# A change to a kernel

A Trainium2 kernel in raw Bass. Each change is traced through the code before it is run; then its result is given, and at the end why.

## The inputs

The reference program's inputs, by name, type and shape:

~~~text
x: float32 [64, 128, 128]
adj: float32 [64, 128, 128]
nodemask: float32 [64, 128]
L0_gnn_W: float32 [128, 128]
L0_gnn_a: float32 [4, 64]
L1_gnn_eps: float32 [1]
L1_gnn_W1: float32 [128, 256]
L1_gnn_b1: float32 [256]
L1_gnn_W2: float32 [256, 128]
L1_gnn_b2: float32 [128]
L2_gnn_weight: float32 [128, 128]
L2_gnn_bias: float32 [128]
L3_gnn_weight: float32 [5, 128, 128]
L3_gnn_w_ih: float32 [384, 128]
L3_gnn_w_hh: float32 [384, 128]
L3_gnn_b_ih: float32 [384]
L3_gnn_b_hh: float32 [384]
~~~

## The kernel

This version passes the check below. Parts that the changes do not touch are left out, as marked.

~~~python
from contextlib import ExitStack
import concourse.bass as bass
from concourse import mybir
from concourse.alu_op_type import AluOpType as ALU
ACT = mybir.ActivationFunctionType
AXIS = mybir.AxisListType
F32 = mybir.dt.float32
F16 = mybir.dt.float16
BF16 = mybir.dt.bfloat16
I32 = mybir.dt.int32
GRAPHS, NODES, DIM = 64, 128, 128
HEADS = 4
HEAD_DIM = DIM // HEADS
HIDDEN = 256
GRU_STEPS = 5
GATES = 3
GROUP = 4
GROUPS = GRAPHS // GROUP
COLS = GROUP * NODES
STREAMS = 2
PAIRS = GROUPS // STREAMS
BANKS = 4
SLOTS = STREAMS * GRU_STEPS
LOOP_FROM = 2
EPS = 1e-5
SLOPE = 0.2
MASKED = -(2.0 ** 120)
LO_ROW = 32
SCALE_EXP = 12
SCORE_EXP = 7
LEAST = 2.0 ** -60
def mm(nc, out, lhsT, rhs, start=True, stop=True):
    return nc.tensor.matmul(out, lhsT, rhs, start=start, stop=stop)
def build(nc, io):
    with ExitStack() as ctx:
        def sb(name, shape, dt=F32):
            return ctx.enter_context(nc.sbuf_tensor(name, shape, dt))
        t = {}
        t["x"] = sb("x_all", [128, GRAPHS, DIM])
        t["edges"] = sb("edges", [128, GRAPHS, NODES], F16)
        t["h0T"] = sb("h0T", [128, GRAPHS, NODES])
        t["ident"] = sb("ident", [128, 128])
        t["ident16"] = sb("ident16", [128, 128], F16)
# ... lines 44 to 55 left out
        t["gru_w"] = sb("gru_w", [128, 2, GRU_STEPS + 1, GATES * DIM], F16)
        t["gates_b"] = sb("gates_b", [128, 9])
        t["mask"] = sb("mask", [128, GRAPHS])
        psum = ctx.enter_context(nc.psum_tensor("psum", [128, STREAMS, BANKS, 512], F32))
        prologue(nc, io, t, psum)
        first_layers(nc, io, t, psum)
        gru_layer(nc, io, t, psum)
B_R, B_Z, B_NZ, B_IN, B_HN, UNSCALE, N_UNSCALE, SCALE, E_UNSCALE = range(9)
def prologue(nc, io, t, psum):
    with ExitStack() as ctx:
        def sb(name, shape, dt=F32):
            return ctx.enter_context(nc.sbuf_tensor(name, shape, dt))
        def sem(name):
            return ctx.enter_context(nc.semaphore(name))
# ... lines 70 to 89 left out
        turned = sem("weights_transposed")
# ... lines 91 to 96 left out
        P = psum[:, :, :, :].rearrange("p s b c -> p (s b) c")
# ... lines 98 to 119 left out
        @block.sync
        def _(sp):
            for out, in_ in loads:
                sp.dma_start(out, in_).then_inc(loaded, 16)
            with nc.allow_non_contiguous_dma(reason="bias vectors of 256 or 384 numbers, one per partition"):
                for out, in_ in columns:
                    sp.dma_start(out, in_).then_inc(loaded, 16)
        @block.gpsimd
        def _(pool):
            for k, eye in enumerate((t["ident"], t["ident16"], t["identb"])):
                pool.memset(eye[:, :], 0.0).then_inc(glink, 1)
                pool.wait_ge(glink, k + 1)
                pool.affine_select(out=eye[:, :], in_=eye[:, :], compare_op=ALU.not_equal, fill=1.0, base=0,
                                   pattern=[[-1, 128]], channel_multiplier=1).then_inc(made, 1)
            pool.memset(ones[:, :], 1.0).then_inc(made, 1)
            links = 3
            for pick, row in ((t["pick_i"], 0), (t["pick_j"], HEADS)):
                pool.memset(pick[:, :, :], 0.0).then_inc(glink, 1)
                links += 1
                for part in (0, LO_ROW):
                    pool.wait_ge(glink, links)
                    pool.affine_select(out=pick[:, :, :], in_=pick[:, :, :], compare_op=ALU.not_equal, fill=1.0,
                                       base=-(row + part), pattern=[[-1, HEADS], [0, 128]],
                                       channel_multiplier=1).then_inc(glink, 1)
                    links += 1
        @block.tensor
        def _(pe):
            pe.wait_ge(made, 4)
            pe.wait_ge(loaded, all_loaded)
            sources = [gw[:, l, :] for l in range(GRU_STEPS)] + [wi[:, k, :] for k in range(GATES)] + \
                      [wh[:, k, :] for k in range(GATES)]
            for k, src in enumerate(sources):
                nc.tensor.transpose(P[:, k // 4, k % 4 * 128:(k % 4 + 1) * 128], src, t["ident"][:, :])
            nc.tensor.transpose(P[:, 2, 384:384 + GRAPHS], nm[:, :], t["ident"][0:64, 0:64]).then_inc(turned, 1)
            pe.wait_ge(kept, 1)
            for l in range(GRU_STEPS):
                last = mm(nc, P[:, 3 + l, 0:GATES * DIM], gwT[:, l, :], wiT[:, :])
            last.then_inc(fused, 1)
            pe.wait_ge(maxed, 1)
            nc.tensor.transpose(P[0:1, 0, 0:128], top[:, 0:1], t["ident"][:, :])
            nc.tensor.transpose(P[0:1, 0, 128:256], top[:, 1:2], t["ident"][:, :]).then_inc(scale_step, 1)
            pe.wait_ge(maxed, 2)
            mm(nc, P[:, 1, 0:2], ones[:, :], top1[:, 0:2]).then_inc(scale_step, 1)
        @block.vector
        def _(dve):
# ... lines 165 to 182 left out
            linked(v.tensor_copy(gb[:, B_IN:B_IN + 1], bi[:, 2:3]))
            dve.wait_ge(turned, 1)
            v.tensor_copy(gwT[:, 0:4, :], P[:, 0, :].rearrange("p (l e) -> p l e", l=4))
            v.tensor_copy(gwT[:, 4, :], P[:, 1, 0:128])
# ... lines 187 to 193 left out
            v.tensor_reduce(top[:, 0:1], gf[:, :, :].rearrange("p l c -> p (l c)"), AXIS.X, ALU.max,
                            apply_absolute_value=True).then_inc(maxed, 1)
            dve.wait_ge(scale_step, 1)
            linked(v.tensor_reduce(top1[:, 2:4], P[0:1, 0, 0:256].rearrange("p (k c) -> p k c", k=2), AXIS.X, ALU.max))
            v.tensor_scalar(top1[:, 0:2], top1[:, 2:4], LEAST, None, ALU.max).then_inc(maxed, 1)
            dve.wait_ge(scale_step, 2)
            for k, (exp, scale, unscale) in enumerate(((SCALE_EXP, gb[:, SCALE:SCALE + 1], gb[:, UNSCALE:UNSCALE + 1]),
# ... lines 201 to 216 left out
def first_layers(nc, io, t, psum):
    with ExitStack() as ctx:
        def one(name, shape, dt=F32):
            return ctx.enter_context(nc.sbuf_tensor(name, shape, dt))
        def two(name, shape, dt=F32):
            return [one(f"{name}{s}", shape, dt) for s in range(2)]
        def sem(name):
            return ctx.enter_context(nc.semaphore(name))
        LAYERS = range(4)
# ... lines 226 to 249 left out
        passed = {e: sem(f"{e}_passed") for e in ("vector", "scalar", "gpsimd")}
# ... lines 251 to 282 left out
        z_psum = [sem(f"z_psum{n}") for n in range(2)]
        z_ready = [sem(f"z_ready{n}") for n in range(2)]
# ... lines 285 to 290 left out
        B_LATE, B_TURN, B_HW, B_WIDE = 4, 5, 6, 7
        P = psum[:, :, :, :].rearrange("p s b c -> p (s b) c")
        BACKS = 4
        class Group:
            def __init__(self, p, q, back):
                self.p, self.q, self.back = p, q, back
                self.number = p * 2 + (q - back)
# ... lines 298 to 314 left out
        def slots(eng, slot):
            def one_slot(p, q):
                def at(back):
                    group = Group(p, q, back)
                    return group if group.exists else None
                slot(at)
            for p in range(LOOP_FROM):
                for q in range(2):
                    one_slot(p, q)
            with eng.Fori(LOOP_FROM, GROUPS // 2) as p:
                for q in range(2):
                    one_slot(p, q)
            for q in range(BACKS - 1):
                one_slot(GROUPS // 2, q)
# ... lines 329 to 340 left out
        def _(sp):
            def load(p, first):
                for q in range(2):
                    group = Group(p, q, 0)
                    if not first:
                        sp.wait_ge(x_loaded[q], 16 * p)
                    sp.dma_start(xs(group), io["x"][group.all].rearrange("g n d -> n g d")).then_inc(x_loaded[q], 16)
                    if not first:
                        sp.wait_ge(adjT_psum, group.before(2).count)
                        sp.wait_ge(gone_ready, group.before(2).count)
                        sp.wait_ge(edges_ready, group.before(2).count)
                    sp.dma_start(adj[q][:, :, :], io["adj"][group.all].rearrange("g n m -> n g m"))\
                        .then_inc(adj_loaded[q], 16)
            load(0, True)
            with sp.Fori(1, GROUPS // 2) as p:
                load(p, False)
        @block.gpsimd
        def _(pool):
            wait_apart = apart(pool, "gpsimd")
            def add_self(group):
                pool.wait_ge(adjT_ready, group.count)
                if group.before(2).exists:
                    pool.wait_ge(z_psum[0], group.before(2).count)
                pool.tensor_tensor(adjT1[group.odd][:, :, :], adjT[group.odd][:, :, :],
                                   t["self_eye"][:, :].unsqueeze(1).to_broadcast([128, GROUP, 128]), ALU.add)\
                    .then_inc(adjT1_ready, 1)
            def bias(group, n, b):
                wait_apart(y_ready[n + 1], group.count)
                pool.tensor_tensor(xs(group), xs(group), b[:, :].unsqueeze(1).to_broadcast([128, GROUP, DIM]), ALU.add)\
                    .then_inc(biased[n], 1)
            def less_max(group, g):
                pool.wait_ge(max_done, group.graph_count(g))
                pool.tensor_tensor(prob[:, g, :, :], prob[:, g, :, :],
                                   top[:, g, :].unsqueeze(2).to_broadcast([128, HEADS, NODES]),
                                   ALU.subtract).then_inc(shifted, 1)
            def add_attended(group):
                wait_apart(att_done, group.count)
                pool.tensor_tensor(xs(group), xs(group), att[:, :, :, :].rearrange("p g h d -> p g (h d)"), ALU.add)\
                    .then_inc(x_attended, 1)
            def slot(at):
                if at(1):
                    add_self(at(1))
                if at(2):
                    bias(at(2), 1, t["b3"])
                if at(0):
                    less_max(at(0), 0)
                    less_max(at(0), 1)
                    less_max(at(0), 2)
                if at(1):
                    bias(at(1), 0, t["b2"])
                if at(0):
                    less_max(at(0), 3)
                    add_attended(at(0))
            pool.memset(eps_col[:, :], EPS).then_inc(constants, 1)
            for s in range(2):
                pool.memset(hW[s][:, :, :, HEAD_DIM:], 1.0).then_inc(constants, 1)
            pool.wait_ge(constants, 3)
            slots(pool, slot)
# ... lines 399 to 402 left out
                    last = nc.tensor.transpose(P[:, bank, g * 128:(g + 1) * 128], src[:, g, :], t["ident"][:, :])
# ... lines 404 to 438 left out
                    last = nc.tensor.transpose(P[:, g, h * 128:(h + 1) * 128], prob[:, g, h, :], t["ident"][:, :])
# ... lines 440 to 448 left out
            def neighbours(group, n, bank, near, signal):
                pe.wait_ge(y_ready[n + 1], group.count)
                pe.wait_ge(signal, group.count)
                if n == 1:
                    wait_users(pe, (h0T_kept, group.before(1)))
                for g in range(GROUP):
                    last = mm(nc, P[:, bank, g * 128:(g + 1) * 128], y[n + 1][:, g, :], near[:, g, :])
                last.then_inc(z_psum[n], 1)
# ... lines 457 to 481 left out
            def slot(at):
                if at(1):
                    turn_prob(at(1), 2)
                if at(2):
                    out_0(at(2))
                if at(0):
                    turn_y0(at(0))
                if at(1):
                    turn_prob(at(1), 3)
                    for g in range(GROUP):
                        attend(at(1), g)
                if at(0):
                    score_terms(at(0))
                if at(1):
                    turn_adj(at(1))
                if at(3):
                    turn_y3(at(3))
                if at(0):
                    scores(at(0), 0)
                    scores(at(0), 1)
                    scores(at(0), 2)
                if at(2):
                    neighbours(at(2), 1, B_LATE, adjT[at(2).odd], adjT_ready)
                if at(0):
                    scores(at(0), 3)
                    project(at(0))
                if at(2):
                    out_1(at(2))
                if at(1):
                    neighbours(at(1), 0, B_TURN, adjT1[at(1).odd], adjT1_ready)
                if at(0):
                    turn_prob(at(0), 0)
                if at(1):
                    hidden(at(1), 0, B_WIDE)
                    hidden(at(1), 1, B_TURN)
                if at(0):
                    turn_prob(at(0), 1)
            pe.wait_ge(constants, 3)
            slots(pe, slot)
        @block.scalar
        def _(act):
            a = nc.scalar
            wait_apart = apart(act, "scalar")
            def rstd_of(group, n):
                act.wait_ge(var_ready[n], group.count)
                a.activation(log_var[n][:, :], mean_var[n][:, :, 1], ACT.Ln, bias=eps_col[:, 0:1]).then_inc(log_done[n], 1)
                act.wait_ge(log_done[n], group.count)
                a.activation(rstd[n][:, :], log_var[n][:, :], ACT.Exp, scale=-0.5).then_inc(rstd_ready[n], 1)
            def normalise(group, n):
                wait_apart(shift_ready[n], group.count)
# ... lines 532 to 535 left out
            def keep_hT(group):
                act.wait_ge(yT_psum, group.count)
                if group.before(1).exists:
                    act.wait_ge(e_psum, group.before(1).count)
                    act.wait_ge(hW_psum, group.before(1).count)
                a.activation(hT[:, :], P[:, B_TURN, :], ACT.Relu).then_inc(hT_ready, 1)
            def keep_e(group):
                act.wait_ge(e_psum, group.count)
                if group.before(2).exists:
                    act.wait_ge(score_ready, group.before(2).graph_count(GROUP - 1))
                a.copy(e_parts[group.odd][:, :], P[:, B_WIDE, :]).then_inc(e_hi, 1)
            def keep_hW(group):
                act.wait_ge(hW_psum, group.count)
                if group.before(2).exists:
                    act.wait_ge(att_psum, group.before(2).count)
                a.copy(hW[group.odd][:, :, :, 0:HEAD_DIM],
                       P[:, B_HW, :].rearrange("p (g h d) -> p g h d", g=GROUP, h=HEADS)).then_inc(hW_ready, 1)
            def keep_adjT(group):
                act.wait_ge(adjT_psum, group.count)
                if group.before(2).exists:
                    act.wait_ge(z_psum[1], group.before(2).count)
                a.copy(flat(adjT[group.odd][:, :, :]), P[:, B_TURN, :]).then_inc(adjT_ready, 1)
            def slope(group, g):
                act.wait_ge(score_ready, group.graph_count(g))
                a.activation(prob[:, g, :, :].rearrange("p h m -> p (h m)"), P[:, g, :], ACT.Copy, scale=SLOPE)\
                    .then_inc(sloped, 1)
            def exponential(group, g):
                act.wait_ge(shifted, group.graph_count(g))
                a.activation(prob[:, g, :, :], prob[:, g, :, :], ACT.Exp, scale=t["gates_b"][:, E_UNSCALE:E_UNSCALE + 1])\
                    .then_inc(exp_done, 1)
            def keep_probT(group, g):
                act.wait_ge(probT_psum, group.graph_count(g))
                a.copy(probT[:, g, :, :].rearrange("p h n -> p (h n)"), P[:, g, :]).then_inc(probT_act, 1)
            def keep_z(group, n, bank):
                act.wait_ge(z_psum[n], group.count)
                a.copy(flat(zT[n][:, :, :]), P[:, bank, :]).then_inc(z_ready[n], 1)
            def keep_hidden(group, k, bank):
                act.wait_ge(hid_psum[k], group.count)
                a.activation(hid[:, k, :], P[:, bank, :], ACT.Relu, bias=t["b1"][:, k:k + 1]).then_inc(hid_ready[k], 1)
            def slot(at):
                if at(1):
                    exponential(at(1), 1)
# ... lines 578 to 619 left out
            act.preload_act_table_set("natural_log_exp_and_others")
            act.wait_ge(constants, 3)
            slots(act, slot)
        @block.vector
        def _(dve):
            v = nc.vector
            wait_apart = apart(dve, "vector")
            def moments(group, n, signal, count):
                wait_apart(signal, count)
# ... lines 629 to 655 left out
                v.tensor_scalar(t["edges"][:, group.all, :], adj[group.odd][:, :, :], 0.0, None, ALU.not_equal)\
                    .then_inc(edges_ready, 1)
            def keep_e_lo(group):
                dve.wait_ge(e_hi, group.count)
                v.tensor_tensor(e_parts[group.odd][LO_ROW:2 * LO_ROW, :], P[LO_ROW:2 * LO_ROW, B_WIDE, :],
                                e_parts[group.odd][LO_ROW:2 * LO_ROW, :], ALU.subtract).then_inc(e_lo, 1)
            def leaky(group, g):
                row = prob[:, g, :, :].rearrange("p h m -> p (h m)")
# ... lines 664 to 671 left out
            def divide(group):
# ... lines 673 to 676 left out
                v.tensor_tensor(att[:, :, :, :], sums[:, :, :, 0:HEAD_DIM],
                                rsum[:, :, :].unsqueeze(3).to_broadcast([128, GROUP, HEADS, HEAD_DIM]),
                                ALU.mult).then_inc(att_done, 1)
            def add_out(group, n, bank):
                dve.wait_ge(out_psum[n], group.count)
                dve.wait_ge(biased[n], group.count)
                v.tensor_tensor(xs(group), P[:, bank, :].rearrange("p (g d) -> p g d", g=GROUP), xs(group), ALU.add)\
                    .then_inc(x_added[n], 1)
            def keep_h0T(group):
                dve.wait_ge(h0T_psum, group.count)
                v.tensor_copy(t["h0T"][:, group.all, :], P[:, B_LATE, :].rearrange("p (g n) -> p g n", g=GROUP))\
                    .then_inc(h0T_kept, 1)
            def slot(at):
                if at(1):
                    row_max(at(1), 2)
# ... lines 692 to 734 left out
            slots(dve, slot)
def gru_layer(nc, io, t, psum):
    with ExitStack() as ctx:
        def pair(name, shape, dt=F32):
            return [ctx.enter_context(nc.sbuf_tensor(f"{name}{s}", shape, dt)) for s in range(STREAMS)]
        def sem(name):
            return ctx.enter_context(nc.semaphore(name))
        h = pair("h", [128, COLS])
        hp = pair("h_parts", [128, 2, COLS], F16)
        hn = pair("h_nodes", [128, 2, GROUP, DIM], F16)
        tp = pair("t_parts", [128, 2, COLS], F16)
        r = pair("r", [128, COLS])
        z = pair("z", [128, COLS])
        zc = pair("zc", [128, COLS])
        zh = pair("zh", [128, COLS])
        cand = pair("cand", [128, COLS])
        new = pair("new", [128, COLS])
        out = pair("out", [128, GROUP, DIM])
        hi_ready = sem("hi_ready")
        lo_ready = sem("lo_ready")
        turned = sem("turned")
        nodes_ready = sem("nodes_ready")
        t_psum = sem("t_psum")
        t_hi = sem("t_hi")
        t_lo = sem("t_lo")
        r_psum = sem("r_psum")
        z_psum = sem("z_psum_gru")
        n_psum = sem("n_psum")
        r_ready = sem("r_ready")
        z_ready = sem("z_ready_gru")
        zc_ready = sem("zc_ready")
        zh_ready = sem("zh_ready")
        gated = sem("gated")
        summed = sem("summed")
        cand_ready = sem("cand_ready")
        mixed = sem("mixed")
        h_ready = sem("h_ready")
        back_psum = sem("back_psum")
        out_ready = sem("out_ready")
        stored = [sem(f"stored{s}") for s in range(STREAMS)]
        R, Z, N, T = range(BANKS)
        LAST = SLOTS - STREAMS
        gb = t["gates_b"]
        def col(i):
            return gb[:, i:i + 1]
        def at(p, k):
            return (p - 1, k + SLOTS) if k < 0 else (p + 1, k - SLOTS) if k >= SLOTS else (p, k)
        def nth(p, k):
            return p * SLOTS + (k + 1)
        def group_nth(p, s):
            return p * STREAMS + (s + 1)
        def group(p, s):
            return bass.ds(p * (STREAMS * GROUP) + s * GROUP, GROUP)
        def by_graph(x):
            return x.rearrange("p (g n) -> p g n", g=GROUP)
        def h_in(p, k):
            return t["h0T"][:, group(p, k), :] if k < STREAMS else by_graph(h[k % 2][:, :])
        def pairs(eng, pair_of_slots):
            pair_of_slots(0, False, True)
            with eng.Fori(1, PAIRS - 1) as p:
                pair_of_slots(p, True, True)
            pair_of_slots(PAIRS - 1, True, False)
        block = ctx.enter_context(nc.Block())
        @block.tensor
        def _(pe):
            def gate(bank, which, step, parts, terms, start=False, stop=False):
                for n, (w, m) in enumerate(terms):
                    last = mm(nc, bank, t["gru_w"][:, w, step, which * DIM:(which + 1) * DIM], parts[:, m, :],
                              start and n == 0, stop and n == len(terms) - 1)
                return last
            HI, LO = [(0, 0), (1, 0)], [(0, 1)]
            def back(p, s):
                pe.wait_ge(h_ready, nth(p, LAST + s))
                for g in range(GROUP):
                    last = nc.tensor.transpose(psum[:, s, N, g * 128:(g + 1) * 128], h[s][:, g * 128:(g + 1) * 128],
                                               t["ident"][:, :])
                last.then_inc(back_psum, 1)
            def slot(p, k, before):
                s, step = k % 2, k // 2
                bank = [psum[:, s, b, :] for b in range(BANKS)]
                turn = bank[T].bitcast(F16).rearrange("p (m g c) -> p m g c", m=2, g=GROUP)
                if k < STREAMS and before:
                    back(p - 1, s)
                pe.wait_ge(hi_ready, nth(p, k))
                for g in range(GROUP):
                    nc.tensor.transpose(turn[:, 0, g, :], hp[s][:, 0, g * 128:(g + 1) * 128], t["ident16"][:, :])
                gate(bank[R], 0, GRU_STEPS, hp[s], HI, start=True)
                pe.wait_ge(lo_ready, nth(p, k))
                for g in range(GROUP):
                    last = nc.tensor.transpose(turn[:, 1, g, :], hp[s][:, 1, g * 128:(g + 1) * 128], t["ident16"][:, :])
                last.then_inc(turned, 1)
                gate(bank[R], 0, GRU_STEPS, hp[s], LO)
                gate(bank[Z], 1, GRU_STEPS, hp[s], HI + LO, start=True)
                pe.wait_ge(nodes_ready, nth(p, k))
                for g in range(GROUP):
                    for m in range(2):
                        last = mm(nc, bank[T][:, g * 128:(g + 1) * 128], hn[s][:, m, g, :],
                                  t["edges"][:, p * (STREAMS * GROUP) + (s * GROUP + g), :], m == 0, m == 1)
                last.then_inc(t_psum, 1)
                if k < STREAMS and before:
                    pe.wait_ge(out_ready, group_nth(p - 1, s))
                gate(bank[N], 2, GRU_STEPS, hp[s], HI + LO, start=True, stop=True)
                pe.wait_ge(t_hi, nth(p, k))
                gate(bank[R], 0, step, tp[s], HI)
                gate(bank[Z], 1, step, tp[s], HI[:1])
                pe.wait_ge(t_lo, nth(p, k))
                gate(bank[R], 0, step, tp[s], LO, stop=True).then_inc(r_psum, 1)
                gate(bank[Z], 1, step, tp[s], HI[1:] + LO, stop=True).then_inc(z_psum, 1)
                gate(bank[T], 2, step, tp[s], HI + LO, start=True, stop=True).then_inc(n_psum, 1)
            def pair_of_slots(p, before, after):
                for k in range(SLOTS):
                    slot(p, k, before)
            pairs(pe, pair_of_slots)
            for s in range(STREAMS):
                back(PAIRS - 1, s)
        @block.scalar
        def _(act):
            def candidate(p, k):
                act.wait_ge(summed, nth(p, k))
                nc.scalar.activation(cand[k % 2][:, :], new[k % 2][:, :], ACT.Tanh, bias=col(B_IN), scale=col(UNSCALE))\
                    .then_inc(cand_ready, 1)
            def pair_of_slots(p, before, after):
                for k in range(SLOTS):
                    s = k % 2
                    if k or before:
                        candidate(*at(p, k - 1))
                    act.wait_ge(t_psum, nth(p, k))
                    nc.scalar.copy(tp[s][:, 0, :], psum[:, s, T, :]).then_inc(t_hi, 1)
                    act.wait_ge(r_psum, nth(p, k))
                    nc.scalar.activation(r[s][:, :], psum[:, s, R, :], ACT.Sigmoid, bias=col(B_R), scale=col(UNSCALE))\
                        .then_inc(r_ready, 1)
                    act.wait_ge(z_psum, nth(p, k))
                    nc.scalar.activation(z[s][:, :], psum[:, s, Z, :], ACT.Sigmoid, bias=col(B_Z), scale=col(UNSCALE))\
                        .then_inc(z_ready, 1)
                    nc.scalar.activation(zc[s][:, :], psum[:, s, Z, :], ACT.Sigmoid, bias=col(B_NZ),
                                         scale=col(N_UNSCALE)).then_inc(zc_ready, 1)
            act.preload_act_table_set("sigmoid_and_others")
            pairs(act, pair_of_slots)
            candidate(PAIRS - 1, SLOTS - 1)
        @block.gpsimd
        def _(pool):
            with pool.Fori(0, PAIRS) as p:
                for k in range(SLOTS):
                    s = k % 2
                    pool.wait_ge(z_ready, nth(p, k))
                    pool.tensor_tensor(by_graph(zh[s][:, :]), by_graph(z[s][:, :]), h_in(p, k), ALU.mult)\
                        .then_inc(zh_ready, 1)
                    pool.wait_ge(mixed, nth(p, k))
                    pool.wait_ge(zh_ready, nth(p, k))
                    pool.tensor_tensor(h[s][:, :], cand[s][:, :], zh[s][:, :], ALU.add).then_inc(h_ready, 1)
        @block.vector
        def _(dve):
            v = nc.vector
            def split_hi(p, k):
                hi = hp[k % 2][:, 0, :]
                if k < STREAMS:
                    v.tensor_copy(by_graph(hi), h_in(p, k)).then_inc(hi_ready, 1)
                else:
                    dve.wait_ge(mixed, nth(p, k - STREAMS))
                    dve.wait_ge(zh_ready, nth(p, k - STREAMS))
                    v.tensor_tensor(hi, cand[k % 2][:, :], zh[k % 2][:, :], ALU.add).then_inc(hi_ready, 1)
            def split_lo(p, k):
                if k >= STREAMS:
                    dve.wait_ge(h_ready, nth(p, k - STREAMS))
                dve.wait_ge(hi_ready, nth(p, k))
                v.tensor_tensor(by_graph(hp[k % 2][:, 1, :]), h_in(p, k), by_graph(hp[k % 2][:, 0, :]), ALU.subtract)\
                    .then_inc(lo_ready, 1)
            def add_input(p, k):
                s = k % 2
                dve.wait_ge(gated, nth(p, k))
                dve.wait_ge(n_psum, nth(p, k))
                v.tensor_tensor(new[s][:, :], psum[:, s, T, :], r[s][:, :], ALU.add).then_inc(summed, 1)
            def mix(p, k):
                s = k % 2
                dve.wait_ge(cand_ready, nth(p, k))
                dve.wait_ge(zc_ready, nth(p, k))
                v.tensor_tensor(cand[s][:, :], cand[s][:, :], zc[s][:, :], ALU.mult).then_inc(mixed, 1)
            def finish(p, s):
                dve.wait_ge(back_psum, group_nth(p, s))
                dve.wait_ge(stored[s], 16 * p + 16)
                for g in range(GROUP):
                    graph = p * (STREAMS * GROUP) + (s * GROUP + g)
                    last = v.scalar_tensor_tensor(out[s][:, g, :], psum[:, s, N, g * 128:(g + 1) * 128],
                                                  t["mask"][:, bass.ds(graph, 1)], t["x"][:, graph, :],
                                                  ALU.mult, ALU.add)
                last.then_inc(out_ready, 1)
            def pair_of_slots(p, before, after):
                for k in range(SLOTS):
                    s = k % 2
                    tail = k > 0 or before
                    if tail:
                        add_input(*at(p, k - 1))
                    dve.wait_ge(turned, nth(p, k))
                    v.tensor_copy(hn[s][:, :, :, :].rearrange("p m g c -> p (m g c)"), psum[:, s, T, :].bitcast(F16))\
                        .then_inc(nodes_ready, 1)
                    if k < STREAMS and before:
                        finish(p - 1, s)
                    if tail:
                        mix(*at(p, k - 1))
                    dve.wait_ge(t_hi, nth(p, k))
                    v.tensor_tensor(tp[s][:, 1, :], psum[:, s, T, :], tp[s][:, 0, :], ALU.subtract).then_inc(t_lo, 1)
                    if k + 1 < SLOTS or after:
                        split_hi(*at(p, k + 1))
                        split_lo(*at(p, k + 1))
                    dve.wait_ge(r_ready, nth(p, k))
                    v.scalar_tensor_tensor(r[s][:, :], psum[:, s, N, :], col(B_HN), r[s][:, :], ALU.add, ALU.mult)\
                        .then_inc(gated, 1)
            for s in range(STREAMS):
                dve.sem_inc(stored[s], 16)
            split_hi(0, 0)
            split_lo(0, 0)
            pairs(dve, pair_of_slots)
            add_input(PAIRS - 1, SLOTS - 1)
            mix(PAIRS - 1, SLOTS - 1)
            for s in range(STREAMS):
                finish(PAIRS - 1, s)
        @block.sync
        def _(sp):
            with sp.Fori(0, PAIRS) as p:
                for s in range(STREAMS):
                    sp.wait_ge(out_ready, group_nth(p, s))
                    sp.dma_start(io["out"][group(p, s)].rearrange("g n d -> n g d"), out[s][:, :, :])\
                        .then_inc(stored[s], 16)
            for s in range(STREAMS):
                sp.wait_ge(stored[s], 16 * PAIRS + 16)
NAMES = ["x", "adj", "nodemask", "L0_gnn_W", "L0_gnn_a", "L1_gnn_eps", "L1_gnn_W1", "L1_gnn_b1", "L1_gnn_W2",
         "L1_gnn_b2", "L2_gnn_weight", "L2_gnn_bias", "L3_gnn_weight", "L3_gnn_w_ih", "L3_gnn_w_hh", "L3_gnn_b_ih",
         "L3_gnn_b_hh"]
def kernel(**inputs):
# ... lines 964 to 968 left out
    for name in NAMES:
        a = np.ascontiguousarray(inputs[name])
        arrays[f"in_{name}"] = a
        io[name] = nc.dram_tensor(f"in_{name}", a.shape, mybir.dt.from_np(a.dtype), kind="ExternalInput").ap()
    io["out"] = nc.dram_tensor("out_x", (GRAPHS, NODES, DIM), F32, kind="ExternalOutput").ap()
# ... lines 974 to 977 left out
~~~

## The check

Each version is built for the chip and then run in the instruction-level simulator with its race detector on. The run must end, and the outputs must be finite and agree with the reference within bounds. A version can fail by a data race, a semaphore race, a deadlock, NaN or inf, wrong values, a read of memory that it has not written, or a refusal by the build. The simulator fills memory that was never written with NaN and refuses most reads of bytes that still belong to an earlier tile.

## Change 1, to the kernel above

~~~diff
--- before.py
+++ after.py
@@ -17,8 +17,8 @@
 GROUP = 4
 GROUPS = GRAPHS // GROUP
 COLS = GROUP * NODES
-STREAMS = 2
-PAIRS = GROUPS // STREAMS
+STREAMS = 4
+ROUNDS = GROUPS // STREAMS
 BANKS = 4
 SLOTS = STREAMS * GRU_STEPS
 LOOP_FROM = 2
@@ -56,7 +56,7 @@
         t["gru_w"] = sb("gru_w", [128, 2, GRU_STEPS + 1, GATES * DIM], F16)
         t["gates_b"] = sb("gates_b", [128, 9])
         t["mask"] = sb("mask", [128, GRAPHS])
-        psum = ctx.enter_context(nc.psum_tensor("psum", [128, STREAMS, BANKS, 512], F32))
+        psum = ctx.enter_context(nc.psum_tensor("psum", [128, 2, BANKS, 512], F32))
         prologue(nc, io, t, psum)
         first_layers(nc, io, t, psum)
         gru_layer(nc, io, t, psum)
@@ -735,21 +735,21 @@
             slots(dve, slot)
 def gru_layer(nc, io, t, psum):
     with ExitStack() as ctx:
-        def pair(name, shape, dt=F32):
+        def each(name, shape, dt=F32):
             return [ctx.enter_context(nc.sbuf_tensor(f"{name}{s}", shape, dt)) for s in range(STREAMS)]
         def sem(name):
             return ctx.enter_context(nc.semaphore(name))
-        h = pair("h", [128, COLS])
-        hp = pair("h_parts", [128, 2, COLS], F16)
-        hn = pair("h_nodes", [128, 2, GROUP, DIM], F16)
-        tp = pair("t_parts", [128, 2, COLS], F16)
-        r = pair("r", [128, COLS])
-        z = pair("z", [128, COLS])
-        zc = pair("zc", [128, COLS])
-        zh = pair("zh", [128, COLS])
-        cand = pair("cand", [128, COLS])
-        new = pair("new", [128, COLS])
-        out = pair("out", [128, GROUP, DIM])
+        hp = each("h_parts", [128, 2, COLS], F16)
+        hn = each("h_nodes", [128, 2, GROUP, DIM], F16)
+        tp = each("t_parts", [128, 2, COLS], F16)
+        r = each("r", [128, COLS])
+        z = each("z", [128, COLS])
+        zc = each("zc", [128, COLS])
+        zh = each("zh", [128, COLS])
+        cand = each("cand", [128, COLS])
+        new = each("new", [128, COLS])
+        final = each("final", [128, GROUP, NODES])
+        out = each("out", [128, GROUP, DIM])
         hi_ready = sem("hi_ready")
         lo_ready = sem("lo_ready")
         turned = sem("turned")
@@ -759,6 +759,7 @@
         t_lo = sem("t_lo")
         r_psum = sem("r_psum")
         z_psum = sem("z_psum_gru")
+        h_share = sem("h_share")
         n_psum = sem("n_psum")
         r_ready = sem("r_ready")
         z_ready = sem("z_ready_gru")
@@ -769,194 +770,218 @@
         cand_ready = sem("cand_ready")
         mixed = sem("mixed")
         h_ready = sem("h_ready")
+        passed = sem("gpsimd_passed_gru")
+        final_kept = sem("final_kept")
         back_psum = sem("back_psum")
         out_ready = sem("out_ready")
         stored = [sem(f"stored{s}") for s in range(STREAMS)]
         R, Z, N, T = range(BANKS)
-        LAST = SLOTS - STREAMS
         gb = t["gates_b"]
         def col(i):
             return gb[:, i:i + 1]
-        def at(p, k):
-            return (p - 1, k + SLOTS) if k < 0 else (p + 1, k - SLOTS) if k >= SLOTS else (p, k)
-        def nth(p, k):
-            return p * SLOTS + (k + 1)
-        def group_nth(p, s):
+        class Slot:
+            def __init__(self, p, i, s, back):
+                self.now = (p, i, s)
+                self.count = p * SLOTS + i * STREAMS + (s - back + 1)
+                self.exists = not (isinstance(p, int) and isinstance(i, int)) or 0 < self.count <= SLOTS * ROUNDS
+                if s < back:
+                    s += STREAMS
+                    if isinstance(i, int) and i == 0:
+                        p, i = p - 1, GRU_STEPS
+                    i = i - 1
+                self.p, self.step, self.s = p, i, s - back
+                self.bank = [psum[:, self.s % 2, b, :] for b in range(BANKS)]
+                self.graph = p * (STREAMS * GROUP) + self.s * GROUP
+        def group_count(p, s):
             return p * STREAMS + (s + 1)
         def group(p, s):
             return bass.ds(p * (STREAMS * GROUP) + s * GROUP, GROUP)
+        def state(slot):
+            return t["h0T"][:, group(slot.p, slot.s), :]
         def by_graph(x):
             return x.rearrange("p (g n) -> p g n", g=GROUP)
-        def h_in(p, k):
-            return t["h0T"][:, group(p, k), :] if k < STREAMS else by_graph(h[k % 2][:, :])
-        def pairs(eng, pair_of_slots):
-            pair_of_slots(0, False, True)
-            with eng.Fori(1, PAIRS - 1) as p:
-                pair_of_slots(p, True, True)
-            pair_of_slots(PAIRS - 1, True, False)
+        def slots(eng, slot):
+            def one_slot(p, i, s, ended):
+                def at(back):
+                    found = Slot(p, i, s, back)
+                    return found if found.exists else None
+                slot(at, s, ended)
+            def later_steps(p):
+                with eng.Fori(1, GRU_STEPS) as i:
+                    for s in range(STREAMS):
+                        one_slot(p, i, s, None)
+            for s in range(STREAMS):
+                one_slot(0, 0, s, None)
+            later_steps(0)
+            with eng.Fori(1, ROUNDS) as p:
+                for s in range(STREAMS):
+                    one_slot(p, 0, s, p - 1)
+                later_steps(p)
+            for s in range(STREAMS):
+                one_slot(ROUNDS, 0, s, ROUNDS - 1)
         block = ctx.enter_context(nc.Block())
         @block.tensor
         def _(pe):
-            def gate(bank, which, step, parts, terms, start=False, stop=False):
-                for n, (w, m) in enumerate(terms):
+            def gate(bank, which, step, parts, start=False, stop=False):
+                for n, (w, m) in enumerate([(0, 0), (1, 0), (0, 1)]):
                     last = mm(nc, bank, t["gru_w"][:, w, step, which * DIM:(which + 1) * DIM], parts[:, m, :],
-                              start and n == 0, stop and n == len(terms) - 1)
+                              start and n == 0, stop and n == 2)
                 return last
-            HI, LO = [(0, 0), (1, 0)], [(0, 1)]
+            def turn_parts(now, two_before):
+                turn = now.bank[T].bitcast(F16).rearrange("p (m g c) -> p m g c", m=2, g=GROUP)
+                if two_before:
+                    pe.wait_ge(summed, two_before.count)
+                pe.wait_ge(hi_ready, now.count)
+                for m in range(2):
+                    if m == 1:
+                        pe.wait_ge(lo_ready, now.count)
+                    for g in range(GROUP):
+                        last = nc.tensor.transpose(turn[:, m, g, :], hp[now.s][:, m, g * 128:(g + 1) * 128],
+                                                   t["ident16"][:, :])
+                last.then_inc(turned, 1)
+            def neighbours(now):
+                pe.wait_ge(nodes_ready, now.count)
+                for g in range(GROUP):
+                    for m in range(2):
+                        last = mm(nc, now.bank[T][:, g * 128:(g + 1) * 128], hn[now.s][:, m, g, :],
+                                  t["edges"][:, now.graph + g, :], m == 0, m == 1)
+                last.then_inc(t_psum, 1)
             def back(p, s):
-                pe.wait_ge(h_ready, nth(p, LAST + s))
-                for g in range(GROUP):
-                    last = nc.tensor.transpose(psum[:, s, N, g * 128:(g + 1) * 128], h[s][:, g * 128:(g + 1) * 128],
-                                               t["ident"][:, :])
+                pe.wait_ge(final_kept, group_count(p, s))
+                pe.wait_ge(gated, p * SLOTS + (SLOTS + s - 2 + 1))
+                for g in range(GROUP):
+                    last = nc.tensor.transpose(psum[:, s % 2, N, g * 128:(g + 1) * 128],
+                                               final[s][:, g, :], t["ident"][:, :])
                 last.then_inc(back_psum, 1)
-            def slot(p, k, before):
-                s, step = k % 2, k // 2
-                bank = [psum[:, s, b, :] for b in range(BANKS)]
-                turn = bank[T].bitcast(F16).rearrange("p (m g c) -> p m g c", m=2, g=GROUP)
-                if k < STREAMS and before:
-                    back(p - 1, s)
-                pe.wait_ge(hi_ready, nth(p, k))
-                for g in range(GROUP):
-                    nc.tensor.transpose(turn[:, 0, g, :], hp[s][:, 0, g * 128:(g + 1) * 128], t["ident16"][:, :])
-                gate(bank[R], 0, GRU_STEPS, hp[s], HI, start=True)
-                pe.wait_ge(lo_ready, nth(p, k))
-                for g in range(GROUP):
-                    last = nc.tensor.transpose(turn[:, 1, g, :], hp[s][:, 1, g * 128:(g + 1) * 128], t["ident16"][:, :])
-                last.then_inc(turned, 1)
-                gate(bank[R], 0, GRU_STEPS, hp[s], LO)
-                gate(bank[Z], 1, GRU_STEPS, hp[s], HI + LO, start=True)
-                pe.wait_ge(nodes_ready, nth(p, k))
-                for g in range(GROUP):
-                    for m in range(2):
-                        last = mm(nc, bank[T][:, g * 128:(g + 1) * 128], hn[s][:, m, g, :],
-                                  t["edges"][:, p * (STREAMS * GROUP) + (s * GROUP + g), :], m == 0, m == 1)
-                last.then_inc(t_psum, 1)
-                if k < STREAMS and before:
-                    pe.wait_ge(out_ready, group_nth(p - 1, s))
-                gate(bank[N], 2, GRU_STEPS, hp[s], HI + LO, start=True, stop=True)
-                pe.wait_ge(t_hi, nth(p, k))
-                gate(bank[R], 0, step, tp[s], HI)
-                gate(bank[Z], 1, step, tp[s], HI[:1])
-                pe.wait_ge(t_lo, nth(p, k))
-                gate(bank[R], 0, step, tp[s], LO, stop=True).then_inc(r_psum, 1)
-                gate(bank[Z], 1, step, tp[s], HI[1:] + LO, stop=True).then_inc(z_psum, 1)
-                gate(bank[T], 2, step, tp[s], HI + LO, start=True, stop=True).then_inc(n_psum, 1)
-            def pair_of_slots(p, before, after):
-                for k in range(SLOTS):
-                    slot(p, k, before)
-            pairs(pe, pair_of_slots)
-            for s in range(STREAMS):
-                back(PAIRS - 1, s)
+            def slot(at, s, ended):
+                two_before = at(2)
+                if at(0):
+                    turn_parts(at(0), two_before)
+                if at(1):
+                    pe.wait_ge(t_lo, at(1).count)
+                    gate(at(1).bank[R], 0, at(1).step, tp[at(1).s], stop=True).then_inc(r_psum, 1)
+                    gate(at(1).bank[T], 2, at(1).step, tp[at(1).s], start=True, stop=True).then_inc(n_psum, 1)
+                if ended is not None:
+                    if s == 2 and not at(0):
+                        pe.wait_ge(out_ready, group_count(ended, 0))
+                    if s == 3 and not at(0):
+                        pe.wait_ge(out_ready, group_count(ended, 1))
+                    back(ended, s)
+                if at(0):
+                    if two_before:
+                        pe.wait_ge(zc_ready, two_before.count)
+                    gate(at(0).bank[Z], 1, GRU_STEPS, hp[s], start=True)
+                    neighbours(at(0))
+                if at(1):
+                    gate(at(1).bank[Z], 1, at(1).step, tp[at(1).s], stop=True).then_inc(z_psum, 1)
+                if at(0):
+                    if two_before:
+                        pe.wait_ge(r_ready, two_before.count)
+                    gate(at(0).bank[R], 0, GRU_STEPS, hp[s], start=True)
+                    if ended is not None:
+                        pe.wait_ge(out_ready, group_count(ended, s))
+                    gate(at(0).bank[N], 2, GRU_STEPS, hp[s], start=True, stop=True).then_inc(h_share, 1)
+            slots(pe, slot)
         @block.scalar
         def _(act):
-            def candidate(p, k):
-                act.wait_ge(summed, nth(p, k))
-                nc.scalar.activation(cand[k % 2][:, :], new[k % 2][:, :], ACT.Tanh, bias=col(B_IN), scale=col(UNSCALE))\
-                    .then_inc(cand_ready, 1)
-            def pair_of_slots(p, before, after):
-                for k in range(SLOTS):
-                    s = k % 2
-                    if k or before:
-                        candidate(*at(p, k - 1))
-                    act.wait_ge(t_psum, nth(p, k))
-                    nc.scalar.copy(tp[s][:, 0, :], psum[:, s, T, :]).then_inc(t_hi, 1)
-                    act.wait_ge(r_psum, nth(p, k))
-                    nc.scalar.activation(r[s][:, :], psum[:, s, R, :], ACT.Sigmoid, bias=col(B_R), scale=col(UNSCALE))\
+            a = nc.scalar
+            def slot(at, s, ended):
+                if ended is not None:
+                    act.wait_ge(h_ready, ended * SLOTS + (SLOTS + s + 1))
+                    a.copy(final[s][:, :, :], t["h0T"][:, group(ended, s), :]).then_inc(final_kept, 1)
+                if at(0):
+                    act.wait_ge(t_psum, at(0).count)
+                    a.copy(tp[s][:, 0, :], at(0).bank[T]).then_inc(t_hi, 1)
+                if at(1):
+                    one = at(1)
+                    act.wait_ge(z_psum, one.count)
+                    a.activation(z[one.s][:, :], one.bank[Z], ACT.Sigmoid, bias=col(B_Z), scale=col(UNSCALE))\
+                        .then_inc(z_ready, 1)
+                    a.activation(zc[one.s][:, :], one.bank[Z], ACT.Sigmoid, bias=col(B_NZ), scale=col(N_UNSCALE))\
+                        .then_inc(zc_ready, 1)
+                    act.wait_ge(summed, one.count)
+                    a.activation(cand[one.s][:, :], new[one.s][:, :], ACT.Tanh, bias=col(B_IN), scale=col(UNSCALE))\
+                        .then_inc(cand_ready, 1)
+                if at(0):
+                    act.wait_ge(r_psum, at(0).count)
+                    a.activation(r[s][:, :], at(0).bank[R], ACT.Sigmoid, bias=col(B_R), scale=col(UNSCALE))\
                         .then_inc(r_ready, 1)
-                    act.wait_ge(z_psum, nth(p, k))
-                    nc.scalar.activation(z[s][:, :], psum[:, s, Z, :], ACT.Sigmoid, bias=col(B_Z), scale=col(UNSCALE))\
-                        .then_inc(z_ready, 1)
-                    nc.scalar.activation(zc[s][:, :], psum[:, s, Z, :], ACT.Sigmoid, bias=col(B_NZ),
-                                         scale=col(N_UNSCALE)).then_inc(zc_ready, 1)
             act.preload_act_table_set("sigmoid_and_others")
-            pairs(act, pair_of_slots)
-            candidate(PAIRS - 1, SLOTS - 1)
+            slots(act, slot)
         @block.gpsimd
         def _(pool):
-            with pool.Fori(0, PAIRS) as p:
-                for k in range(SLOTS):
-                    s = k % 2
-                    pool.wait_ge(z_ready, nth(p, k))
-                    pool.tensor_tensor(by_graph(zh[s][:, :]), by_graph(z[s][:, :]), h_in(p, k), ALU.mult)\
+            def slot(at, s, ended):
+                if at(0):
+                    now = at(0)
+                    pool.wait_ge(z_ready, now.count)
+                    pool.sem_inc(passed, 1)
+                    pool.tensor_tensor(by_graph(zh[s][:, :]), by_graph(z[s][:, :]), state(now), ALU.mult)\
                         .then_inc(zh_ready, 1)
-                    pool.wait_ge(mixed, nth(p, k))
-                    pool.wait_ge(zh_ready, nth(p, k))
-                    pool.tensor_tensor(h[s][:, :], cand[s][:, :], zh[s][:, :], ALU.add).then_inc(h_ready, 1)
+                    pool.wait_ge(mixed, now.count)
+                    pool.wait_ge(zh_ready, now.count)
+                    pool.sem_inc(passed, 1)
+                    pool.tensor_tensor(state(now), by_graph(cand[s][:, :]), by_graph(zh[s][:, :]), ALU.add)\
+                        .then_inc(h_ready, 1)
+            pool.sem_inc(h_ready, STREAMS)
+            slots(pool, slot)
         @block.vector
         def _(dve):
             v = nc.vector
-            def split_hi(p, k):
-                hi = hp[k % 2][:, 0, :]
-                if k < STREAMS:
-                    v.tensor_copy(by_graph(hi), h_in(p, k)).then_inc(hi_ready, 1)
-                else:
-                    dve.wait_ge(mixed, nth(p, k - STREAMS))
-                    dve.wait_ge(zh_ready, nth(p, k - STREAMS))
-                    v.tensor_tensor(hi, cand[k % 2][:, :], zh[k % 2][:, :], ALU.add).then_inc(hi_ready, 1)
-            def split_lo(p, k):
-                if k >= STREAMS:
-                    dve.wait_ge(h_ready, nth(p, k - STREAMS))
-                dve.wait_ge(hi_ready, nth(p, k))
-                v.tensor_tensor(by_graph(hp[k % 2][:, 1, :]), h_in(p, k), by_graph(hp[k % 2][:, 0, :]), ALU.subtract)\
-                    .then_inc(lo_ready, 1)
-            def add_input(p, k):
-                s = k % 2
-                dve.wait_ge(gated, nth(p, k))
-                dve.wait_ge(n_psum, nth(p, k))
-                v.tensor_tensor(new[s][:, :], psum[:, s, T, :], r[s][:, :], ALU.add).then_inc(summed, 1)
-            def mix(p, k):
-                s = k % 2
-                dve.wait_ge(cand_ready, nth(p, k))
-                dve.wait_ge(zc_ready, nth(p, k))
-                v.tensor_tensor(cand[s][:, :], cand[s][:, :], zc[s][:, :], ALU.mult).then_inc(mixed, 1)
             def finish(p, s):
-                dve.wait_ge(back_psum, group_nth(p, s))
+                dve.wait_ge(back_psum, group_count(p, s))
                 dve.wait_ge(stored[s], 16 * p + 16)
                 for g in range(GROUP):
                     graph = p * (STREAMS * GROUP) + (s * GROUP + g)
-                    last = v.scalar_tensor_tensor(out[s][:, g, :], psum[:, s, N, g * 128:(g + 1) * 128],
+                    last = v.scalar_tensor_tensor(out[s][:, g, :], psum[:, s % 2, N, g * 128:(g + 1) * 128],
                                                   t["mask"][:, bass.ds(graph, 1)], t["x"][:, graph, :],
                                                   ALU.mult, ALU.add)
                 last.then_inc(out_ready, 1)
-            def pair_of_slots(p, before, after):
-                for k in range(SLOTS):
-                    s = k % 2
-                    tail = k > 0 or before
-                    if tail:
-                        add_input(*at(p, k - 1))
-                    dve.wait_ge(turned, nth(p, k))
-                    v.tensor_copy(hn[s][:, :, :, :].rearrange("p m g c -> p (m g c)"), psum[:, s, T, :].bitcast(F16))\
+            def slot(at, s, ended):
+                if at(0):
+                    dve.wait_ge(h_ready, at(0).count)
+                    v.tensor_copy(by_graph(hp[s][:, 0, :]), state(at(0))).then_inc(hi_ready, 1)
+                if at(2):
+                    two = at(2)
+                    dve.wait_ge(gated, two.count)
+                    dve.wait_ge(n_psum, two.count)
+                    v.tensor_tensor(new[two.s][:, :], two.bank[T], r[two.s][:, :], ALU.add).then_inc(summed, 1)
+                if at(0):
+                    dve.wait_ge(hi_ready, at(0).count)
+                    v.tensor_tensor(by_graph(hp[s][:, 1, :]), state(at(0)), by_graph(hp[s][:, 0, :]), ALU.subtract)\
+                        .then_inc(lo_ready, 1)
+                if at(1):
+                    one = at(1)
+                    dve.wait_ge(t_hi, one.count)
+                    v.tensor_tensor(tp[one.s][:, 1, :], one.bank[T], tp[one.s][:, 0, :], ALU.subtract).then_inc(t_lo, 1)
+                if at(0):
+                    dve.wait_ge(turned, at(0).count)
+                    v.tensor_copy(hn[s][:, :, :, :].rearrange("p m g c -> p (m g c)"), at(0).bank[T].bitcast(F16))\
                         .then_inc(nodes_ready, 1)
-                    if k < STREAMS and before:
-                        finish(p - 1, s)
-                    if tail:
-                        mix(*at(p, k - 1))
-                    dve.wait_ge(t_hi, nth(p, k))
-                    v.tensor_tensor(tp[s][:, 1, :], psum[:, s, T, :], tp[s][:, 0, :], ALU.subtract).then_inc(t_lo, 1)
-                    if k + 1 < SLOTS or after:
-                        split_hi(*at(p, k + 1))
-                        split_lo(*at(p, k + 1))
-                    dve.wait_ge(r_ready, nth(p, k))
-                    v.scalar_tensor_tensor(r[s][:, :], psum[:, s, N, :], col(B_HN), r[s][:, :], ALU.add, ALU.mult)\
+                if at(2):
+                    two = at(2)
+                    dve.wait_ge(cand_ready, two.count)
+                    dve.wait_ge(zc_ready, two.count)
+                    v.tensor_tensor(cand[two.s][:, :], cand[two.s][:, :], zc[two.s][:, :], ALU.mult).then_inc(mixed, 1)
+                if ended is not None:
+                    finish(ended, s)
+                if at(1):
+                    one = at(1)
+                    dve.wait_ge(r_ready, one.count)
+                    dve.wait_ge(h_share, one.count)
+                    v.scalar_tensor_tensor(r[one.s][:, :], one.bank[N], col(B_HN), r[one.s][:, :], ALU.add, ALU.mult)\
                         .then_inc(gated, 1)
             for s in range(STREAMS):
                 dve.sem_inc(stored[s], 16)
-            split_hi(0, 0)
-            split_lo(0, 0)
-            pairs(dve, pair_of_slots)
-            add_input(PAIRS - 1, SLOTS - 1)
-            mix(PAIRS - 1, SLOTS - 1)
-            for s in range(STREAMS):
-                finish(PAIRS - 1, s)
+            slots(dve, slot)
         @block.sync
         def _(sp):
-            with sp.Fori(0, PAIRS) as p:
+            with sp.Fori(0, ROUNDS) as p:
                 for s in range(STREAMS):
-                    sp.wait_ge(out_ready, group_nth(p, s))
+                    sp.wait_ge(out_ready, group_count(p, s))
                     sp.dma_start(io["out"][group(p, s)].rearrange("g n d -> n g d"), out[s][:, :, :])\
                         .then_inc(stored[s], 16)
             for s in range(STREAMS):
-                sp.wait_ge(stored[s], 16 * PAIRS + 16)
+                sp.wait_ge(stored[s], 16 * ROUNDS + 16)
 NAMES = ["x", "adj", "nodemask", "L0_gnn_W", "L0_gnn_a", "L1_gnn_eps", "L1_gnn_W1", "L1_gnn_b1", "L1_gnn_W2",
          "L1_gnn_b2", "L2_gnn_weight", "L2_gnn_bias", "L3_gnn_weight", "L3_gnn_w_ih", "L3_gnn_w_hh", "L3_gnn_b_ih",
          "L3_gnn_b_hh"]
~~~

### Trace

1. The diff, in order.
 - Constants: `STREAMS = 4`, `ROUNDS = GROUPS // STREAMS` = 4, so `SLOTS` = 20.
 - `psum` is fixed at `[128, 2, BANKS, 512]`.
 - Buffers: `h` goes, `final` comes, and every list has four members.
 - Semaphores: `h_share`, `passed` and `final_kept` are added.
 - Helpers: `Slot`, `group_count`, `state` and `slots` replace `at`, `nth`, `group_nth`, `h_in` and `pairs`.
 - PE: three stages per slot over `at(0)`, `at(1)`, with `back` gated by `final_kept` and `gated`.
 - ACT: copies the state to `final`, then tp, z, zc, cand and r.
 - Pool: updates h0T in place and starts `h_ready` at 4.
 - DVE: reordered over `at(0)`, `at(1)`, `at(2)`.
 - SP: the same loop over `ROUNDS`.

2. Space. Eleven tiles of 2048 bytes per stream make 22528, times 4 = 90112 bytes. The printed persistent tiles: x 32768, edges 16384, h0T 32768, ident 512, ident16 256, gru_w 9216, gates_b 36, mask 256 = 92196. The sum is 182308. The Trainium skill's SBUF page gives about 208 KiB usable, 212992 bytes, leaving about 30 KB for the persistent tiles on lines 44 to 55, which are left out. PSUM stays at 8 banks, and `P` still reaches bank 7.

3. Slot numbering. Call n = 20p + 4i + s + 1. p=0, i=0 gives 1..4; the i loop gives 5..20; p=1..3 gives 21..80; the drain `one_slot(ROUNDS, 0, s, ROUNDS - 1)` stands at 81..84. `at(back)` has count n - back. For s < back at i=0 it becomes step 4 of round p-1, as it must; with `i` in a register it becomes i-1. At n=1, `at(1)` has count 0 and does not exist. In the drain `at(0)` never exists, `at(1)` exists only at s=0 (count 80), and `at(2)` at s=0 and s=1 (79, 80).

4. Is the state read early? `pool.sem_inc(h_ready, STREAMS)` makes `h_ready` 4, and slot m raises it to m+4. DVE's `dve.wait_ge(h_ready, at(0).count)` at slot n therefore needs slot n-4 finished, which is the same stream's previous step. At slot 5 the value 5 needs slot 1. At slot 21 stream 0 starts a new group, so the wait is merely stronger than needed.

5. PSUM reuse: halves alternate, so slot n shares banks with n-2.
 - T: `turn_parts` waits `summed` n-2, the last reader. `neighbours` overwrites after `nodes_ready` n. The candidate gate on T waits `t_lo` n-1, and DVE issued that only after `t_hi` n-1, so both readers are done.
 - Z: opened after `zc_ready` n-2, closed in slot n+1. The Z opened in between lies in the other half.
 - R: opened after `r_ready` n-2, closed in slot n+1, again with the other half between.
 - N: overwritten by slot n after n-2's reader. In an ordinary step DVE's `summed` n-2, for which PE waits, follows `gated` n-2, which orders it.
 No two accumulation groups are open in one bank.

6. SBUF reuse, stream s, four slots apart. hp at n is written after DVE waited `h_share` n-4 in slot n-3, PE's last read of it. r at n is written by ACT after it waited `summed` n-4. hn follows `turned` n, which PE reaches after its earlier reads. z, zc and cand for n-1 are rewritten after `z_psum` n-1, which PE reaches in slot n after `hi_ready` n, which DVE raised after `h_ready` n, which is Pool's slot n-4. Those bytes belonged to slot n-5, so their readers are past. The in-place h0T update waits `mixed` and `zh_ready`; DVE's lo read precedes it through `lo_ready`, `turned` and the later chain. `final[s]` is rewritten a whole round after its transposes. These are ordered.

7. Can the steady state stall? ACT at slot n waits `summed` n-1, raised by DVE at slot n+1. DVE gets there after `gated` n-1 in slot n, which needs `r_ready` n-1 from ACT's slot n-1 and `h_share` n-1 from PE's slot n-1. DVE's first wait in n+1 is `h_ready` n+1, meaning Pool's slot n-3, fed by `mixed` n-3 in DVE's slot n-1. ACT's `r_psum` n comes from PE's slot n+1 after `t_lo` n, which needs only `t_hi` n and DVE's slot n+1. No cycle appears for a middle slot.

8. The output turn in a middle round: n = 21 + s, ended = 0. ACT waits `h_ready` 20+s+1 = n, the final state of slot n-4. PE's `back` waits `pe.wait_ge(gated, p * SLOTS + (SLOTS + s - 2 + 1))` = 19+s = n-2. For s=0 that is 19, for s=2 it is 21, for s=3 it is 22. These exist: slots 21 and 22 are real slots of the next round, whose `gated` DVE raises at 22 and 23. N is free by then, and `out_ready` guards the gate on N afterwards.

9. Does the same formula hold in the drain, where the next round has no slots? ended = 3 for s = 0..3, and `back(ended, s)` is called in each. The target is 60 + 20 + s - 1 = 79 + s: 79, 80, 81, 82.
 Increments of `gated`: the only line is DVE's `.then_inc(gated, 1)` under the last `if at(1):`. It runs at n = 2..80 (79 times) and at drain s=0 (`at(1)` is 80), while at drain s=1 `at(1)` has count 81, beyond `SLOTS * ROUNDS` = 80, so `exists` is false. The final value is 80.

10. Running the drain:
 - s=0: PE closes slot 80, then `back(3, 0)` wants 79, met in DVE's slot 80. DVE runs `finish(3, 0)`, then `gated` becomes 80.
 - s=1: `back(3, 1)` wants 80, met. DVE sums and mixes slot 80, and Pool finishes it.
 - s=2: PE passes `out_ready` for (3, 0), value 13, and `final_kept` 15, then waits `gated` >= 81. Nothing remains that raises it.
 DVE then stops in `finish(3, 2)` on `back_psum` 15, and SP stops on `out_ready` 15. The explicit `out_ready` waits for s=2 and s=3 protect the bank but leave the `gated` wait in force.

11. Remaining places. `final` in the drain waits `h_ready` 81..84; 80 slots plus 4 gives 84, so that closes. `stored` starts at 16 and each round waits 16p+16 as before. `passed` is raised and never waited upon, so it cannot block or be raced. Pool touches only SBUF. Whether PE accepts a register-valued `step` for the stationary operand is something the Trainium skill does not say; register-valued indices into `edges` already feed PE as the moving operand.

12. Weighing. No unordered access was found before the drain. The wait for `gated` 81 against a final value of 80 is certain on every schedule, and with it the last two groups can never be turned. The forecast is that the run stops with PE, DVE and SP waiting.

Verdict before the run: it deadlocks (chance of passing: 3 in 100).

### Result

The version deadlocked.

~~~text
DeadlockException: Deadlock detected!
simulate(): machine quiescent with 13 timeline(s) still parked — deadlock:
  The program has branches, so an instruction said to be still to come may never run.
  Core 0: PE is stuck at I-3870 (Matmult, kernel.py:853): gated (Sem197) is 80 and must be >= 81. Everything found on this core that adds to it has run; DVE I-4939 (TensorScalarPtr, kernel.py:971) is the last in program order.
  Core 0: ACT is stuck at I-5025 (EventSemaphore, just after kernel.py:891): barrier_Pool_Activation_PE_DVE_SP_release (Sem97) is 0 and must be >= 1. PL I-5034 (EventSemaphore) would add 4, but comes 1 instruction after I-5033, where PL is stuck.
  Core 0: SP is stuck at I-5182 (FusedRegOps, just before kernel.py:981): out_ready (Sem205) is 14 and must be >= 15. DVE I-4957 (TensorScalarPtr, kernel.py:935) would add 1, but comes 4 instructions after I-4953, where DVE is stuck; 1 more instruction would add to it.
  Core 0: PL is stuck at I-5033 (EventSemaphore): barrier_Pool_Activation_PE_DVE_SP_gather (Sem96) is 1 and must be >= 4. SP I-5030 (Drain) would add 1, but comes 10 instructions after I-5182, where 
~~~

## Trying a fix

Steps 9 and 10 found it: PE's stop at `gated` 80 against 81 is `back(3, 2)`, and SP's `out_ready` 14 against 15 follows from it. The repair must wait for `gated` only where slot n-2 exists. The message is cut in its PL line.

~~~diff
--- before.py
+++ after.py
@@ -849,5 +849,4 @@
             def back(p, s):
                 pe.wait_ge(final_kept, group_count(p, s))
-                pe.wait_ge(gated, p * SLOTS + (SLOTS + s - 2 + 1))
                 for g in range(GROUP):
                     last = nc.tensor.transpose(psum[:, s % 2, N, g * 128:(g + 1) * 128],
@@ -867,4 +866,6 @@
                     if s == 3 and not at(0):
                         pe.wait_ge(out_ready, group_count(ended, 1))
+                    if two_before:
+                        pe.wait_ge(gated, two_before.count)
                     back(ended, s)
                 if at(0):
~~~

`two_before.count` equals the old target, 20p + s - 1, in every middle round and gives 79 and 80 in the drain. At drain s=2 and s=3 it is absent, and the `out_ready` waits for 13 and 14 cover the last readers of the N banks. `final_kept` and `stored` reach their targets. The risk is a wrong value or race that the stop hid in the last two groups. A pass is likely. Chance of passing: 86 in 100.

The patched version passed the check.

The patched version passed in the simulator; it was not run on a chip. The patch cures the fault: the `gated` wait stays wherever slot n-2 exists, and the two `out_ready` waits already in `slot` guard the N banks at drain s=2 and s=3. Targets in the middle rounds are unchanged, so no overlap and no part of the change is given up. Both hunks ran together. No other printed place shows the same slip.

## Why change 1 failed

A wait above the total of all increments never ends; that follows from the code and the message. A chip would hang too: no engine adds an 81st increment.

Before the change each stream had its own N bank, and `back` waited for the final `h_ready` of that stream. That state is computed from `cand`, which follows the `gated` read of the same bank, so the single wait also covered the bank's last reader. With four streams on two halves the last reader belongs to another stream. At drain s=0 and s=1 it is the `gated` read of slots 79 and 80; at drain s=2 and s=3 it is a `finish`, which `out_ready` reports.

The trace in hindsight. The forecast was right. Steps 9 and 10 decided it, and the message confirms them. Two details are false, and neither touches the verdict. In step 5 no R of the other half opens between: PE closes R of slot n early in slot n+1 and opens R of slot n+1 only at that slot's end. In step 10 PE runs only the R and T gates of slot 80 before `back(3, 0)`; its Z gate comes after. The doubt of step 11 about a register-valued `step` for the stationary operand is settled for the simulator, since the run reached the drain and the patched version passed; for the chip it is not run. Step 2 could not form the full space total because persistent tiles are left out; the build accepted the kernel.

To carry over. When a software pipeline drains through the same slot function, compute each semaphore target in the drain slots and compare it with the total that the semaphore can reach, any starting increment included. A formula meaning "two slots before" fails once that slot does not exist.
